# A change to a kernel

A Trainium2 kernel in raw Bass. Each change is traced through the code before it is run; then its result is given, and at the end why.

## The inputs

From the reference program:

~~~python
kernel_name = 'mk_metaformer_d1_conv_nchw256_r4_01f3b1'
~~~

The reference program's inputs, by name, type and shape:

~~~text
x: float32 [8, 64, 32, 32]
L0_conv_Wqkv: float32 [192, 64]
L0_conv_bqkv: float32 [192]
L0_conv_Wout: float32 [64, 64]
L0_conv_bout: float32 [64]
L0_ffn_Wr: float32 [64, 8]
L0_ffn_br: float32 [8]
L0_ffn_W1: float32 [8, 64, 128]
L0_ffn_b1: float32 [8, 128]
L0_ffn_W2: float32 [8, 128, 64]
L0_ffn_b2: float32 [8, 64]
L0_ffn_gamma: float32 [64]
L0_ffn_beta: float32 [64]
~~~

## The kernel

This version passes the check below. Parts that the changes do not touch are left out, as marked.

~~~python
from contextlib import ExitStack
import concourse.bass as bass
from concourse import mybir
from concourse.alu_op_type import AluOpType as ALU
F32 = mybir.dt.float32
F16 = mybir.dt.float16
BF16 = mybir.dt.bfloat16
U32 = mybir.dt.uint32
ACT = mybir.ActivationFunctionType
AX_X = mybir.AxisListType.X
P = 128
B, C, N = 8, 64, 1024
NP = B // 2
CH = N // P
G2 = 2 * CH
HALF = N // 2
HEADS = 8
D = C // HEADS
E, F = 8, 128
TOP = 2
RSQRT = 13.314428630185905
RS_A0, RS_A1, RS_A2, RS_A3 = -3.0727744284785232, 1.6324990948619877, 2.8033168883754556, 4.4108093219280375
CAPACITY = float(-(-(B * N * 5 // 4) // E))
# ... lines 24 to 38 left out
def build_program(nc, x_tok, x_cha, small, w12, consts, constb, out):
    with ExitStack() as ctx:
        def sb(name, shape, dt=F32):
            return ctx.enter_context(nc.sbuf_tensor(name, shape, dt))
        def sem(name):
            return ctx.enter_context(nc.semaphore(name))
# ... lines 45 to 48 left out
        XT = sb("XT", [P, NP, N])
        X = sb("X", [P, NP, N])
        T = sb("T", [P, NP, N])
        UT = sb("UT", [P, NP, CH, P + 2])
        U = sb("U", [P, NP, N])
        SQ = sb("SQ", [P, 2, N])
# ... lines 55 to 59 left out
        ZS, V, OUT = U, XT, XT
        w1f = SQ[:, 0, :]
# ... lines 62 to 71 left out
        p1s = sb("p1s", [P, 2, 2, C])
# ... lines 73 to 81 left out
        cbs = sb("cbs", [P, B])
# ... lines 83 to 86 left out
        r2 = sb("r2", [P, NP, G2])
# ... lines 88 to 90 left out
        R3 = sb("R3", [P, 2, 3, G2], BF16)
        RR = sb("RR", [3 * G2, 2, P], BF16)
        sw = sb("sw", [P, NP * P])
        wrbd = sb("wrbd", [P, 32])
# ... lines 95 to 101 stand in the diff
        rsm = sb("rsm", [P, 8, B])
        m8 = sb("m8", [P, B, 8])
        i8 = sb("i8", [P, B, 8], U32)
        wk = sb("wk", [P, B, TOP])
        w1g = sb("w1g", [P, 2, TOP, 2, 2, F], F16)
        w2g = sb("w2g", [P, 2, 2, TOP, C])
        iota = sb("iota", [P, E])
        i8f = sb("i8f", [P, TOP, B])
        hot = sb("hot", [P, TOP, B * E])
        hb = sb("hb", [P, 3, B * E])
        b1s = sb("b1s", [P, TOP, B])
        wz = sb("wz", [P, HALF], BF16)
# ... lines 114 to 117 left out
        def w(name, p0=0, p1=P):
            a, b = OFF_W[name]
            return wsm[p0:p1, a:b]
        def cf(name, p0=0, p1=P):
            a, b = OFF_C[name]
            return cst[p0:p1, a:b]
        def cb(name, p0=0, p1=P):
            a, b = OFF_B[name]
            return cstb[p0:p1, a:b]
        def moments(i):
            src = small_bank[0][:, 0:HALF].rearrange("p (g r) -> p g r", r=32)
# ... lines 129 to 137 left out
        pA = ctx.enter_context(nc.psum_tensor("pA", [P, N], F32))
        pB = ctx.enter_context(nc.psum_tensor("pB", [P, N], F32))
        pC = ctx.enter_context(nc.psum_tensor("pC", [P, N], F32))
        pS = ctx.enter_context(nc.psum_tensor("pS", [P, HALF], F32))
        pM = ctx.enter_context(nc.psum_tensor("pM", [P, HALF], F32))
        ut, tt = pA, pA
        cv = [[pC[:, 0:HALF], pC[:, HALF:N]], [pS[:, :], pB[:, HALF:N]]] * 2
        rb = [[pB[:, HALF:N], pA[:, HALF:N]], [pS[:, :], pM[:, :]], [pC[:, 0:HALF], pC[:, HALF:N]], [pS[:, :], pM[:, :]]]
# ... lines 146 to 154 left out
        ps_aw = pB[:, 0:HALF]
        ps_b1, ps_mt, ps_cb = ps_p1, ps_vb, [q[:, 388:392] for q in small_bank]
        ps_w1 = [pM[:, :], pB[:, HALF:N]]
        ps_w2 = [pC[:, 0:HALF // 2], pC[:, HALF:HALF + HALF // 2]]
        ps_st, ps_sc = pM, [pS, pB]
# ... lines 160 to 166 stand in the diff
        s_xh = [[sem(f"s_xh{p}{h}") for h in range(2)] for p in range(2)]
        s_x = [sem(f"s_x{p}") for p in range(NP)]
        s_ut = [sem(f"s_ut{p}") for p in range(NP)]
# ... lines 170 to 178 stand in the diff
        def split3(engine, link, b, n, src, done):
            to = slice(b, b + n)
            link(engine.tensor_copy(R3[:, to, 0, :], src))
            engine.tensor_tensor(rd[:, to, :], src, R3[:, to, 0, :], ALU.subtract)
            link(engine.tensor_tensor(R3[:, to, 1, :], src, R3[:, to, 0, :], ALU.subtract))
            engine.tensor_tensor(R3[:, to, 2, :], rd[:, to, :], R3[:, to, 1, :], ALU.subtract).then_inc(done, 1)
        def add_residual(engine, queue, p, h):
            queue.wait_ge(s["vv"], 2 * p + h + 1)
            queue.wait_ge(s["tbeta"], p + 1)
            cols = slice(h * HALF, (h + 1) * HALF)
            engine.tensor_tensor(OUT[:, p, cols], V[:, p, cols], T[:, p, cols], ALU.add).then_inc(s_fin[2 * p + h], 1)
        @block.sync
        def _(sp):
# ... lines 192 to 200 left out
            for b in range(2):
                cols = slice(b * HALF, (b + 1) * HALF)
                for half, src, done in ((0, HI, s["hi"]), (1, LO, s["lo"])):
                    sp.wait_ge(done, b + 1)
                    for h in range(2):
                        sp.dma_start(ST[half * C:(half + 1) * C, b, h * HALF:(h + 1) * HALF],
                                     src[h * C:(h + 1) * C, 0, cols]).then_inc(s_st[b], 16)
            for p in range(1, NP):
                for half, src, done in ((0, HI, s["hi"]), (1, LO, s["lo"])):
                    sp.wait_ge(done, 2 * p + 2)
                    for h in range(2):
                        sp.dma_start(ST[half * C:(half + 1) * C, 2 * p:2 * p + 2, h * HALF:(h + 1) * HALF],
                                     src[h * C:(h + 1) * C, p, :].rearrange("c (b n) -> c b n", b=2)
                                     ).then_inc(s_st[p + 1], 16)
# ... lines 215 to 221 stand in the diff
                sp.wait_ge(s_out[p], 64)
        @block.scalar
        def _(act):
            for p in range(2):
                act.dma_start(XT[:, p, HALF:N], x_tok[:, p, HALF:N]).then_inc(s_xh[p][1], 16)
            act.dma_start(cst[:, :], consts).then_inc(s_cst, 16)
            for part, done in ((0, s_w1), (1, s_w2)):
                for h in range(2):
                    act.dma_start(w12_sb[h * C:(h + 1) * C, part * HALF:(part + 1) * HALF],
                                  w12[part * C:(part + 1) * C, h * HALF:(h + 1) * HALF]).then_inc(done, 16)
            act.dma_start(cstb[:, :], constb).then_inc(s_cstb, 16)
            for p in range(NP):
                for b in range(2):
                    act.dma_start(X[C:P, p, b * HALF:(b + 1) * HALF],
                                  x_cha[b * C:(b + 1) * C, p, HALF:N]).then_inc(s_x[p], 16)
            def evac_gram(g):
                act.wait_ge(s["gram"], g + 1)
                nc.scalar.copy(Gs[:, g, :], ps_g[g]).then_inc(s["gs"], 1)
            def evac_u(p):
                act.wait_ge(s["tb"], p + 1)
                nc.scalar.copy(U[:, p, :], ut[:, :]).then_inc(s["u"], 1)
            def softmax_exp(g):
                act.wait_ge(s["sms"], g + 1)
# ... lines 245 to 247 left out
                last.then_inc(s["exs"], 1)
            def evac_b1(g):
                act.wait_ge(s["b1"], g + 1)
                nc.scalar.copy(B1s[:, g, :, :], ps_b1[g]).then_inc(s["b1s"], 1)
            def evac_mt(g):
                act.wait_ge(s["mt"], g + 1)
                nc.scalar.copy(MTs[:, 2 * g:2 * g + 2, :], ps_mt[g]).then_inc(s["mts"], 1)
            def split_w1(h):
                act.wait_ge(s["w1p"], h + 1)
                src = ps_w1[h].rearrange("p (e f) -> p e f", f=F)
                e = slice(h * E // 2, (h + 1) * E // 2)
                nc.scalar.mul(w1hl[:, e, 0, :], src, S_W).then_inc(s["w1h"], 1)
                nc.scalar.mul(w1f[:, h * HALF:(h + 1) * HALF], ps_w1[h], S_W).then_inc(s["w1f"], 1)
            def evac_scores(p):
                act.wait_ge(s["st"], p + 1)
                if p >= 2:
                    act.wait_ge(s["sc"], p - 1)
# ... lines 265 to 269 left out
            def square_t(p, b):
                act.wait_ge(s["t"], 2 * p + b + 1)
                cols = slice(b * HALF, (b + 1) * HALF)
                nc.scalar.activation(UF[:, p, cols], T[:, p, cols], ACT.Square).then_inc(s["sq2"], 1)
            def round_hi(p, b):
                act.wait_ge(s_uf[2 * p + b], 1)
                cols = slice(b * HALF, (b + 1) * HALF)
                nc.scalar.copy(HI[:, p, cols], UF[:, p, cols]).then_inc(s["hi"], 1)
            def add_beta(p):
                nc.scalar.activation(T[:, p, :], T[:, p, :], ACT.Identity, bias=w("beta")).then_inc(s["tbeta"], 1)
            act.wait_ge(s["wcp"], 1)
# ... lines 281 to 284 left out
            act.wait_ge(s["sqz"], 1)
            for h in range(2):
                nc.scalar.copy(wrbd[h * C:(h + 1) * C, h * E:(h + 1) * E],
                               ps_aw[h * C:(h + 1) * C, 3 * C:3 * C + E]).then_inc(s["wrd"], 1)
            nc.scalar.copy(wvc[:, :], ps_aw[:, 300:300 + C]).then_inc(s["wcv"], 1)
            act.wait_ge(s["bvz"], 1)
            act.wait_ge(s_wsm, 16)
            for b in range(2):
                nc.scalar.copy(bvbd[b * C:(b + 1) * C, b:b + 1], w("bv", b * C, (b + 1) * C)).then_inc(s["bvd"], 1)
# ... lines 294 to 309 left out
            for b in range(2):
                square_t(1, b)
            evac_scores(0)
            evac_scores(1)
# ... lines 314 to 330 stand in the diff
            def first_expert(k, b):
                act.wait_ge(s["top"], 1)
                return nc.scalar.value_load(i8[0:1, b, k:k + 1], min_val=0, max_val=E - 1)
            def square_last(b):
                act.wait_ge(s["mm2"], TOP * NP - 1 + b)
                cols = slice(b * HALF, (b + 1) * HALF)
                nc.scalar.activation(SQ[:, 1, cols], y_ps[:, cols], ACT.Square,
                                     bias=c2[:, B - 2 + b:B - 1 + b]).then_inc(s["sq3"], 1)
# ... lines 339 to 342 left out
            def evac_z_last():
                act.wait_ge(s["gc"], 1)
                nc.scalar.activation(ZS[:, NP - 1, HALF:N], y_ps[:, HALF:N], ACT.Identity, bias=gc2[:, :],
                                     scale=w("gamma")).then_inc(s["zs"], 1)
            def gelu_bias(p, k, b):
                if p == 0:
                    return w("b1T")[:, bass.ds(first_expert(k, b), 1)]
                act.wait_ge(s["b1d"], TOP)
                return b1s[:, k, 2 * p + b:2 * p + b + 1]
            def gelu(step, i):
                bias = gelu_bias(*unit(step, i))
                act.wait_ge(s["mm1"], 2 * step + i + 1)
                if step >= 2:
                    act.wait_ge(s["mm2"], step - 1)
                nc.scalar.activation(H[:, step % 2, i, :], h_ps[i][:, :], ACT.Gelu, bias=bias,
                                     scale=1.0 / (S_U * S_W)).then_inc(s["gelu"], 1)
            def square_z(p):
                act.wait_ge(s["mm2"], TOP * (p + 1))
                act.wait_ge(s["c2d"], 1)
                if p >= 2:
                    act.wait_ge(s["row3"], p - 1)
                for n, b in enumerate((1, 0)):
                    if n:
                        act.wait_ge(s["zs"], 2 * p + 1)
                    cols = slice(b * HALF, (b + 1) * HALF)
                    nc.scalar.activation(SQ[:, p % 2, cols], y_ps[:, cols], ACT.Square,
                                         bias=c2[:, 2 * p + b:2 * p + b + 1]).then_inc(s["sq3"], 1)
            def evac_rows3(p):
                act.wait_ge(s["row3"], p + 1)
# ... lines 372 to 402 stand in the diff
            def link(ins):
                count[0] += 1
                ins.then_inc(s["pool"], 1)
                pool.wait_ge(s["pool"], count[0])
            nc.gpsimd.memset(wz[:, :], 1.0).then_inc(s["wz"], 1)
            nc.gpsimd.memset(UT[:, :, :, 0:P + 2:P + 1], 1.0).then_inc(s["ones"], 1)
            nc.gpsimd.memset(bvbd[:, :], 0.0).then_inc(s["bvz"], 1)
            def low(p, b):
                pool.wait_ge(s["hi"], 2 * p + b + 1)
                cols = slice(b * HALF, (b + 1) * HALF)
                nc.gpsimd.tensor_tensor(LO[:, p, cols], UF[:, p, cols], HI[:, p, cols],
                                        ALU.subtract).then_inc(s["lo"], 1)
            def low_w1(h):
                pool.wait_ge(s["w1f"], h + 1)
                e = slice(h * E // 2, (h + 1) * E // 2)
                nc.gpsimd.tensor_tensor(w1hl[:, e, 1, :],
                                        w1f[:, h * HALF:(h + 1) * HALF].rearrange("p (e f) -> p e f", f=F),
                                        w1hl[:, e, 0, :], ALU.subtract).then_inc(s["w1l"], 1)
            def load_expert(p, k, b):
                return nc.gpsimd.value_load(i8[0:1, 2 * p + b, k:k + 1], min_val=0, max_val=E - 1)
            def gather_w1(p, k, b, expert):
                if p >= 2:
                    pool.wait_ge(s["mm1"], 2 * TOP * (p - 1))
                nc.gpsimd.tensor_copy(w1g[:, p % 2, k, b, :, :], w1hl[:, bass.ds(expert, 1), :, :]).then_inc(s["w1g"], 1)
            def load_experts(p):
                pool.wait_ge(s["top"], min(p + 1, 3))
# ... lines 429 to 433 left out
            def gather_w2(p, experts):
                if p >= 2:
                    pool.wait_ge(s["mm2"], TOP * (p - 1))
                for k in range(TOP):
                    for b in range(2):
                        nc.gpsimd.tensor_tensor(w2g[:, p % 2, b, k, :], w2c[:, bass.ds(experts[k][b] * C, C)],
                                                wk[:, 2 * p + b, k:k + 1].broadcast_to([P, C]),
                                                ALU.mult).then_inc(s["g2"], 1)
            def root_last(b):
                pool.wait_ge(s["mh"], 1)
                pool.wait_ge(s["red3"], NP + b)
                cols = slice(b * G2 // 2, (b + 1) * G2 // 2)
                nc.gpsimd.tensor_tensor(r3[:, NP - 1, cols], v3[:, NP - 1, cols],
                                        mhalf[:, 0:1].broadcast_to([P, G2 // 2]), ALU.pow).then_inc(s["pow3"], 1)
# ... lines 448 to 454 stand in the diff
            pool.wait_ge(s["sqz"], 2)
            pool.wait_ge(s["iota"], E)
            for h in range(2):
                nc.gpsimd.memset(wrbd[h * C:(h + 1) * C, 2 * E + h:2 * E + h + 1], C ** -0.5).then_inc(s["wrz"], 1)
# ... lines 459 to 467 stand in the diff
            low(0, 0)
            low(0, 1)
            pool.wait_ge(s["top"], 1)
            pool.wait_ge(s["w1h"], 2)
            pool.wait_ge(s["w1l"], 2)
            pool.wait_ge(s["w2v"], 2)
            experts = [[0, 0], [0, 0]]
            for b in range(2):
                experts[1][b] = load_expert(0, 1, b)
# ... lines 477 to 486 stand in the diff
                low(p, 0)
                low(p, 1)
            for p in range(NP):
# ... lines 490 to 504 left out
        def _(dve):
            count = [0]
            def link(ins, between=None):
                count[0] += 1
                ins.then_inc(s["dve"], 1)
                if between:
                    between()
                dve.wait_ge(s["dve"], count[0])
            def rsqrt(v, m, out, done, between=None, at=0):
# ... lines 514 to 524 left out
                nc.vector.scalar_tensor_tensor(out=out, in0=t, scalar=RS_A3, in1=y, op0=ALU.add,
                                               op1=ALU.mult).then_inc(done, 1)
# ... lines 527 to 534 left out
            def rstd1(p, n, between=None):
                cols = slice(p * G2, (p + n) * G2)
# ... lines 537 to 562 left out
            def att_scores(g):
                dve.wait_ge(s["s_ps"], g + 1)
                link(nc.vector.tensor_tensor(sm[:, g, :, :], vbs[:, g, 1, :, :], ps_s[g], ALU.add))
                nc.vector.tensor_reduce(nmx[:, g, :], sm[:, g, :, :], AX_X, ALU.max, negate=True).then_inc(s["sms"], 1)
            def att_probs(g):
                dve.wait_ge(s["exs"], g + 1)
                link(nc.vector.reciprocal(ssum[:, g, 1, :], ssum[:, g, 0, :]))
                nc.vector.tensor_tensor(A[:, g, :, :], Ex[:, g, :, :],
                                        ssum[:, g, 1, :].unsqueeze(2).broadcast_to([P, 2, C]),
                                        ALU.mult).then_inc(s["a_sb"], 1)
            def att_bias(g):
                dve.wait_ge(s["mts"], g + 1)
                nc.vector.tensor_tensor(cbs[:, 4 * g:4 * g + 4], w("bout").broadcast_to([P, 4]), ps_cb[g],
                                        ALU.add).then_inc(s["cbs"], 1)
            def residual1(p, batches=(0, 1)):
                dve.wait_ge(s["cbs"], p // 2 + 1)
                dve.wait_ge(s_x[p], 64)
                for b in batches:
                    cols, i = slice(b * HALF, (b + 1) * HALF), 2 * p + b
                    dve.wait_ge(s["conv"], i + 1)
                    nc.vector.scalar_tensor_tensor(out=T[:, p, cols], in0=cv[p][b], scalar=cbs[:, i:i + 1],
                                                   in1=X[:, p, cols], op0=ALU.add, op1=ALU.add).then_inc(s["t"], 1)
            def turned_stats(p, b):
                dve.wait_ge(s["tt"], 2 * (p - NP // 2) + b + 1)
# ... lines 587 to 589 left out
                last.then_inc(s["bt"], 1)
            def squared_stats():
                dve.wait_ge(s["sc"], 2)
                dve.wait_ge(s["msq"], 1)
                nc.vector.tensor_tensor(square_sums(bst2, 0, 2), moments(1), msq[:, :].rearrange("p (g h) -> p g h", h=2),
                                        ALU.subtract).then_inc(s["bt"], 1)
            def rstd2():
                dve.wait_ge(s["bt"], NP + 1)
                dve.wait_ge(s["pow1"], NP // 2)
                link(nc.vector.tensor_scalar(v2[:, :].rearrange("p (k h) -> p k h", h=2), square_sums(bst2, 0, NP),
                                             RSQRT / (C * S_U ** 2), RSQRT * EPS_T / S_U ** 2, ALU.mult, ALU.add))
                rsqrt(v2[:, :], NP * G2, r2[:, :, :].rearrange("p n k -> p (n k)"), s["pow2"])
# ... lines 602 to 618 stand in the diff
                dve.wait_ge(s["rb"], i + 1)
                cols = slice(b * HALF, (b + 1) * HALF)
                nc.vector.tensor_tensor(UF[:, p, cols], T[:, p, cols], rb[p][b], ALU.mult).then_inc(s_uf[i], 1)
            for p in range(2):
                for j in range(CH):
# ... lines 624 to 649 left out
            turned_stats(3, 0)
            squared_stats()
            turned_stats(3, 1)
# ... lines 653 to 678 stand in the diff
            def indices(i):
                return nc.vector.max_index(i8[:, i, :], m8[:, i, :], rout[:, 3, i * E:(i + 1) * E])
            largest(0)
            link(largest(1), lambda: (largest(2), largest(3)))
            indices(0)
            indices(1).then_inc(s["top"], 1)
            for i in range(4, B):
                last = largest(i)
            link(last)
# ... lines 688 to 694 stand in the diff
            link(nc.vector.reduce_sum(rsm[:, 0, :], be(rx[:, 1, 0:B * E]), AX_X))
            link(nc.vector.tensor_scalar(rsm[:, 1, :], rsm[:, 0, :], E / 2.0, None, ALU.subtract))
# ... lines 697 to 710 stand in the diff
            dve.wait_ge(s["top"], 3)
            dve.wait_ge(s["iota"], E)
            for k in range(TOP):
                last = nc.vector.tensor_copy(i8f[:, k, :], i8[:, :, k])
            link(last)
            for k in range(TOP):
                last = nc.vector.tensor_tensor(be(hot[:, k, :]), iota[:, :].unsqueeze(1).broadcast_to([P, B, E]),
# ... lines 718 to 723 left out
            for k in range(TOP):
                nc.vector.reduce_sum(b1s[:, k, :], be(hb[:, k, :]), AX_X).then_inc(s["b1d"], 1)
            dve.wait_ge(s["wkd"], 1)
            dve.wait_ge(s["b1d"], TOP)
            for k in range(TOP):
                last = nc.vector.tensor_tensor(be(hb[:, k, :]), be(hot[:, k, :]), over_e(wk[:, :, k]), ALU.mult)
            link(last)
            link(nc.vector.tensor_tensor(hb[:, 2, :], hb[:, 0, :], hb[:, 1, :], ALU.add))
# ... lines 732 to 739 stand in the diff
                dve.wait_ge(s["mm2"], TOP * (p + 1))
                for b in range(2):
                    if b:
                        dve.wait_ge(s["sq3"], 2 * p + 1)
                    cols, i = slice(b * HALF, (b + 1) * HALF), 2 * p + b
                    nc.vector.tensor_scalar(ZS[:, p, cols], y_ps[:, cols], c2[:, i:i + 1], w("gamma"),
                                            ALU.add, ALU.mult).then_inc(s["zs"], 1)
            def rstd3(p):
                dve.wait_ge(s["mom3"], p + 1)
                pm = moments_of(pM)
                nc.vector.tensor_scalar(by_half(v3[:, p, :]), pm[:, 0], RSQRT, RSQRT * EPS_T, ALU.mult,
                                        ALU.add).then_inc(s["red3"], 1)
                dve.wait_ge(s["red3"], p + 1)
                if p == 0:
                    dve.wait_ge(s["pow2"], 1)
                else:
                    dve.wait_ge(s["pow3"], p)
                rsqrt(v3[:, p, :], G2, r3[:, p, :], s["pow3"])
# ... lines 758 to 762 left out
            def scale_z(p, h):
                dve.wait_ge(s["rb3"], 2 * p + h + 1)
                cols = slice(h * HALF, (h + 1) * HALF)
                nc.vector.tensor_tensor(V[:, p, cols], ZS[:, p, cols], rb3[p][h], ALU.mult).then_inc(s["vv"], 1)
            def evac_z_first():
                dve.wait_ge(s["sq3"], 2 * NP - 1)
                nc.vector.tensor_scalar(ZS[:, NP - 1, 0:HALF], y_ps[:, 0:HALF], c2[:, B - 2:B - 1], w("gamma"),
                                        ALU.add, ALU.mult).then_inc(s["zs"], 1)
            def variance_last(b):
                dve.wait_ge(s["mom3"], NP + b)
                nc.vector.tensor_scalar(v3[:, NP - 1, b * G2 // 2:(b + 1) * G2 // 2].rearrange("p (q r) -> p q r", r=2),
                                        ps_last[b].rearrange("p (q r) -> p q r", r=32)[:, :, 0:2], 1.0, EPS_T,
# ... lines 775 to 784 stand in the diff
            scale_z(NP - 2, 0)
            scale_z(NP - 2, 1)
            variance_last(1)
            add_residual(nc.vector, dve, NP - 2, 0)
            add_residual(nc.vector, dve, NP - 2, 1)
            scale_z(NP - 1, 0)
# ... lines 791 to 794 left out
        def _(pe):
            mm = nc.tensor.matmul
            def half(ap, b):
                return ap[b * C:(b + 1) * C]
            def gram(p):
                g, l = p // 2, p % 2
                pe.wait_ge(s["ones"], 1)
# ... lines 802 to 807 left out
                if l:
                    last.then_inc(s["gram"], 1)
            def transpose_u(p):
# ... lines 811 to 814 left out
                    last = nc.tensor.transpose(ut[:, j * P:(j + 1) * P], UT[:, p, j, 1:P + 1], cf("ident"))
                last.then_inc(s["tb"], 1)
            def att_p1(g):
                pe.wait_ge(s["gs"], g + 1)
# ... lines 819 to 825 left out
                last.then_inc(s["p1"], 1)
# ... lines 827 to 852 left out
            def conv(p, b):
# ... lines 854 to 870 left out
                    last = nc.tensor.transpose(tt[:, j * P:(j + 1) * P], T[:, p, j * P:(j + 1) * P], cf("ident"))
                last.then_inc(s["tt"], 1)
            def scores(p):
# ... lines 874 to 884 left out
                if p >= NP // 2:
                    last.then_inc(s["st"], 1)
            def squares(p):
                pe.wait_ge(s["sq2"], 2 * p + 2)
# ... lines 889 to 892 left out
                last.then_inc(s["st"], 1)
            def turn_scores(p):
                pe.wait_ge(s["sr"], p + 1)
                pe.wait_ge(s["cbs"], p // 2 + 1)
                pe.wait_ge(s["mts"], p // 2 + 1)
# ... lines 898 to 901 left out
                    last = nc.tensor.transpose(ps_sc[p // 2][:, at:at + P], SR[:, p % 2, b * P:(b + 1) * P], cf("ident"))
                last.then_inc(s["sc"], 1)
# ... lines 904 to 910 left out
                    last = nc.tensor.transpose(bank[:, k * P:(k + 1) * P], rw[:, k * P:(k + 1) * P], cf("ident"))
                last.then_inc(done, 1)
            def turn(dst, l):
                return nc.tensor.transpose(dst, R3[:, l, :, :].rearrange("p k g -> p (k g)"), cb("identb"))
            def spread(dst, j0, n, p):
                for k in range(n):
                    j = j0 + k
                    last = mm(dst[:, k * P:(k + 1) * P], cb("sel")[0:3 * G2, j * P:(j + 1) * P],
                              RR[:, p % 2, :], start=True, stop=True)
                return last
            def spread2(p, b):
                pe.wait_ge(s["pow2"], 1)
                if p == 0:
# ... lines 924 to 930 stand in the diff
                else:
                    pe.wait_ge(s_uf[2 + b], 1)
                for k in range(CH // 2):
                    for h in range(2):
                        i = 2 * (b * CH // 2 + k) + h
# ... lines 936 to 953 stand in the diff
                    pe.wait_ge(s["vv"], min(2 * p + h, 2 * NP - 4))
                spread(rb3[p][h], h * CH // 2, CH // 2, p).then_inc(s["rb3"], 1)
            def centre_w1():
                pe.wait_ge(s_w1, 32)
                pe.wait_ge(s["wcv"], 1)
# ... lines 959 to 972 stand in the diff
                    mm(pM[:, :], wz[:, 0:P], wz[:, :], start=True, stop=True)
            warm_up(20)
            pe.wait_ge(s_cst, 16)
            pe.wait_ge(s_wsm, 16)
            mm(ps_aw[:, 0:3 * C + E], cf("cen2"), w("wT"), start=True, stop=True)
            mm(ps_aw[:, 260:260 + E], cf("cen2"), w("b2T"), start=True, stop=True)
# ... lines 979 to 981 left out
            last.then_inc(s["wcp"], 1)
# ... lines 983 to 1008 left out
            for b in range(2):
                conv(3, b)
# ... lines 1011 to 1013 left out
            turn_t(2, 1)
            turn_scores(0)
            turn_t(3, 0)
# ... lines 1017 to 1036 stand in the diff
                pe.wait_ge(s["top"], 1)
                expert = nc.tensor.value_load(i8[0:1, b, 0:1], min_val=0, max_val=E - 1)
                pe.wait_ge(s_st[b], 64)
                for a in range(2):
                    for h in range(2):
                        cols = slice(h * HALF, (h + 1) * HALF)
                        last = mm(h_ps[b][:, cols], w1hl[:, bass.ds(expert, 1), a, :], ST[:, b, cols],
                                  start=(a == 0), stop=(a == 1))
                last.then_inc(s["mm1"], 1)
            def up(step, i):
                p, k, b = unit(step, i)
                pe.wait_ge(s["w1g"], 2 * (TOP * p + k) + b - 1)
                pe.wait_ge(s["gelu"], 2 * (step - 1) + i + 1)
                for n, (a, src, done) in enumerate(((0, HI, s["hi"]), (1, HI, s["hi"]), (0, LO, s["lo"]))):
                    if k == 0 and n != 1:
                        pe.wait_ge(done, 2 * p + b + 1)
                    for h in range(2):
                        last = mm(h_ps[i][:, h * HALF:(h + 1) * HALF],
                                  w1g[h * C:(h + 1) * C, p % 2, k, b, a, :],
# ... lines 1056 to 1070 stand in the diff
            def down(step, i):
                p, k, b = unit(step, i)
                pe.wait_ge(s["gelu"], 2 * step + i + 1)
                pe.wait_ge(s["g2"], 2 * (TOP * p + k) + b + 1)
                for h in range(2):
                    last = mm(half(y_ps[:, b * HALF:(b + 1) * HALF], h), w2g[:, p % 2, b, k, :],
                              H[:, step % 2, i, h * HALF:(h + 1) * HALF],
# ... lines 1078 to 1080 left out
            def rows3(p):
# ... lines 1082 to 1084 left out
                else:
                    pe.wait_ge(s_uf[6], 1)
                    pe.wait_ge(s_uf[7], 1)
                moment_rows(pM, 0, SQ[:, p % 2, :]).then_inc(s["row3"], 1)
# ... lines 1089 to 1096 left out
            def rows_last(b):
# ... lines 1098 to 1100 left out
                for q in range(4):
                    last = mm(ps_last[b][32 * q:32 * (q + 1), :], cf("mean2"),
                              SQ[:, 1, b * HALF + q * P:b * HALF + (q + 1) * P], start=True, stop=True)
                last.then_inc(s["row3"], 1)
# ... lines 1105 to 1110 stand in the diff
                    for h in range(2):
                        i = b * G2 // 2 + 2 * k + h
                        last = mm(half(rb3[NP - 1][b][:, k * P:(k + 1) * P], h),
                                  r3[:, NP - 1, i:i + 1].broadcast_to([P, C]), cf("ident"), start=True, stop=True)
                last.then_inc(s["rb3"], 1)
# ... lines 1116 to 1124 stand in the diff
            for b in range(2):
                up(2, b)
            for b in range(2):
                spread2(3, b)
            for step in range(3, TOP * NP):
                q, odd = (step - 5) // TOP, step % TOP
# ... lines 1131 to 1145 left out
                if not odd and step >= 4:
                    turn3((step - 4) // TOP)
            down(TOP * NP - 1, 0)
            turn3(NP - 2)
            rows_last(0)
            down(TOP * NP - 1, 1)
            columns_last(0)
            spread3(NP - 2, 0)
# ... lines 1154 to 1160 stand in the diff
    import ml_dtypes
    import numpy as np
    import concourse.bacc as bacc
    from concourse.bass_utils import run_bass_kernel_spmd
# ... lines 1165 to 1196 left out
    sel = np.zeros((P, CH, P), np.float32)
# ... lines 1198 to 1214 left out
~~~

## The check

Each version is built for the chip and then run in the instruction-level simulator with its race detector on. The run must end, and the outputs must be finite and agree with the reference within bounds. A version can fail by a data race, a semaphore race, a deadlock, NaN or inf, wrong values, a read of memory that it has not written, or a refusal by the build. The simulator fills memory that was never written with NaN and refuses most reads of bytes that still belong to an earlier tile. The race detector takes semaphore waits and drains, with what follows from them, as order. Queue order serves between TensorE's matmuls and transposes, except in the row-tile case below; on another engine it does not order a compute instruction's write after an earlier compute instruction's read, whatever the distance. It also counts as data races, when nothing orders them, two engines on one PSUM bank and 32-partition quadrant, reads included; two matmuls from different row tiles of one tiling mode into one bank and quadrant; and two Pool instructions in which different Q7 cores both read or both write the same 16 partitions, the cores being counted from each operand's start partition. A wait on an engine's compute instruction covers its earlier compute instructions. Most reads of SBUF or PSUM bytes last written under another tensor's name are refused, padding included.

## Change 1, to the kernel above

~~~diff
--- before.py
+++ after.py
@@ -95,7 +95,8 @@
         sqbd = sb("sqbd", [P, 32])
         msq = sb("msq", [P, 2 * G2])
         SR = sb("SR", [P, 2, 2 * P])
-        brz = sb("brz", [P, 2 * P])
+        brz = sb("brz", [P, B * E])
+        ssw = sb("ssw", [P, B * E])
         ones_m = sb("ones_m", [P, P])
         rout = sb("rout", [P, 4, B * E])
         rx = sb("rx", [P, 2, (E + 1) * B])
@@ -160,7 +161,8 @@
         ps_rt3 = [pS[0:3 * G2, 0:P // 2].bitcast(BF16)] * (NP - 1)
         rb3 = [[pS[:, :], pS[:, :]]] * (NP - 2) + [[pS[:, :], pB[:, HALF:N]], [pA[:, 0:HALF], pA[:, HALF:N]]]
         ps_last = [pM[:, 0:P], pB[:, 0:P]]
-        ps_lg = [pM, pA[:, 0:HALF]]
+        ps_lg = pM[:, 0:B * E]
+        px = [pB[:, i * B * E:(i + 1) * B * E] for i in range(3)]
         s_cst, s_cstb, s_wsm, s_w1, s_w2 = sem("s_cst"), sem("s_cstb"), sem("s_wsm"), sem("s_w1"), sem("s_w2")
         s_uf = [sem(f"s_uf{i}") for i in range(B)]
         s_xt = [sem(f"s_xt{p}") for p in range(NP)]
@@ -170,9 +172,9 @@
         s_fin = [sem(f"s_fin{i}") for i in range(2 * NP)]
         s_st = [sem(f"s_st{p}") for p in range(NP + 1)]
         s_out = [sem(f"s_out{p}") for p in range(NP)]
-        names = ("ones wz iota onesm brzz brz wrz wrd w1f wcp wcv bvz bvd gram gs tb u p1 p1s s_ps sms exs a_sb b1 b1s mt mts "
-                 "cbs conv t mh gc sq2 sqz msq st sr w1p w1h w1l w2p w2v pow1 tt bt sc red2 pow2 rb hi lo lgm lg lr rexp1 rexp2 "
-                 "half_tanh rx1 rx2 rx3 wkd top w1g "
+        names = ("ones wz iota onesm brz wrz wrd w1f wcp wcv bvz bvd gram gs tb u p1 p1s s_ps sms exs a_sb b1 b1s mt mts "
+                 "cbs conv t mh gc sq2 sqz msq st sr w1p w1h w1l w2p w2v pow1 tt bt sc red2 pow2 rb hi lo lg rexp1 rexp2 "
+                 "ssw half_tanh rx1 rx2 rx3 wkd top w1g "
                  "g2 b1d c2d mm1 gelu mm2 zs sq3 row3 rw3 mom3 red3 pow3 s3 rt3 rr3 rb3 vv tbeta dve pool").split()
         s = {n: sem("s_" + n) for n in names}
         block = ctx.enter_context(nc.Block())
@@ -215,7 +217,7 @@
             for p in range(NP):
                 for b in range(2):
                     sp.wait_ge(s_fin[2 * p + b], 1)
-                    for h in range(2 if p < NP - 1 else 1):
+                    for h in range(2 if p < NP - 2 else 1):
                         sp.dma_start(out[b * C:(b + 1) * C, p, h * HALF:(h + 1) * HALF],
                                      OUT[h * C:(h + 1) * C, p, b * HALF:(b + 1) * HALF]).then_inc(s_out[p], 16)
             for p in range(NP):
@@ -314,17 +316,16 @@
             square_means()
             evac_scores(2)
             evac_scores(3)
-            round_hi(0, 0)
-            act.wait_ge(s["rx1"], 1)
-            nc.scalar.activation(rout[:, 2, :], rout[:, 1, :], ACT.Exp).then_inc(s["rexp1"], 1)
-            round_hi(0, 1)
             act.wait_ge(s["w2p"], 1)
             for h in range(2):
                 nc.scalar.copy(w2c[:, h * HALF // 2:(h + 1) * HALF // 2], ps_w2[h]).then_inc(s["w2v"], 1)
+            round_hi(0, 0)
+            act.wait_ge(s["rx1"], 1)
+            nc.scalar.activation(px[0], rout[:, 1, :], ACT.Exp).then_inc(s["rexp1"], 1)
+            round_hi(0, 1)
             nc.scalar.activation(gtab[:, :], w("bout"), ACT.Gelu)
             act.wait_ge(s["rx2"], 1)
             nc.scalar.activation(rx[:, 1, :], rx[:, 0, :], ACT.Tanh, scale=0.5).then_inc(s["rexp2"], 1)
-            round_hi(1, 0)
             def half_tanh():
                 act.wait_ge(s["rx3"], 1)
                 nc.scalar.activation(rsm[:, 7, :], rsm[:, 6, :], ACT.Tanh, scale=0.5).then_inc(s["half_tanh"], 1)
@@ -372,31 +373,39 @@
                 if p >= 2:
                     act.wait_ge(s["mom3"], p - 1)
                 nc.scalar.copy(RW[:, p % 2, 0:HALF // 2], pM[:, 0:HALF // 2]).then_inc(s["rw3"], 1)
-            for step in range(TOP * NP):
+            gelu(0, 0)
+            half_tanh()
+            gelu(0, 1)
+            gelu(1, 0)
+            round_hi(1, 0)
+            gelu(1, 1)
+            round_hi(1, 1)
+            for b in range(2):
+                round_hi(2, b)
+            square_z(0)
+            for i in range(2):
+                gelu(2, i)
+            for b in range(2):
+                round_hi(3, b)
+            for step in range(3, TOP * NP):
                 p, k = step // TOP, step % TOP
-                if k == 1 and p >= 1:
+                if k == 1 and p >= 2:
                     square_z(p - 1)
                 gelu(step, 0)
-                if k == 1 and p >= 1:
+                if k == 1:
                     evac_rows3(p - 1)
-                if step == 0:
-                    half_tanh()
                 gelu(step, 1)
-                if step == 0:
-                    round_hi(1, 1)
-                elif step + 1 < NP:
-                    for b in range(2):
-                        round_hi(step + 1, b)
-                if k == 1:
-                    add_beta(p)
+                if step != TOP * NP - 2:
+                    add_beta(min(step - 3, 3))
             for b in range(2):
                 square_last(b)
                 evac_rows_last(b)
             evac_z_last()
-            for b in range(2):
-                act.wait_ge(s_fin[2 * NP - 2 + b], 1)
-                act.dma_start(out[b * C:(b + 1) * C, NP - 1, HALF:N],
-                              OUT[C:P, NP - 1, b * HALF:(b + 1) * HALF]).then_inc(s_out[NP - 1], 16)
+            for p in range(NP - 2, NP):
+                for b in range(2):
+                    act.wait_ge(s_fin[2 * p + b], 1)
+                    act.dma_start(out[b * C:(b + 1) * C, p, HALF:N],
+                                  OUT[C:P, p, b * HALF:(b + 1) * HALF]).then_inc(s_out[p], 16)
         @block.gpsimd
         def _(pool):
             count = [0]
@@ -448,7 +457,6 @@
             nc.gpsimd.memset(wrbd[:, :], 0.0).then_inc(s["sqz"], 1)
             nc.gpsimd.memset(sqbd[:, :], 0.0).then_inc(s["sqz"], 1)
             nc.gpsimd.memset(mhalf[:, :], -0.5).then_inc(s["mh"], 1)
-            nc.gpsimd.memset(brz[:, :], 0.0).then_inc(s["brzz"], 1)
             nc.gpsimd.memset(ones_m[:, :], 1.0 / (S_U * N)).then_inc(s["onesm"], 1)
             for e in range(E):
                 nc.gpsimd.memset(iota[:, e:e + 1], float(e)).then_inc(s["iota"], 1)
@@ -459,9 +467,8 @@
                 nc.gpsimd.memset(sqbd[h * C:(h + 1) * C, 2 * E + 2 + h:2 * E + 3 + h], 1.0).then_inc(s["wrz"], 1)
                 pool.wait_ge(s["wrz"], 2 * h + 2)
             pool.wait_ge(s_wsm, 16)
-            pool.wait_ge(s["brzz"], 1)
-            nc.gpsimd.tensor_copy(brz[:, :].rearrange("p (b k e) -> p b k e", b=4, e=E)[:, :, 0, :],
-                                  w("br").unsqueeze(1).broadcast_to([P, 4, E])).then_inc(s["brz"], 1)
+            nc.gpsimd.tensor_copy(brz[:, :].rearrange("p (b e) -> p b e", e=E),
+                                  w("br").unsqueeze(1).broadcast_to([P, B, E])).then_inc(s["brz"], 1)
             pool.wait_ge(s["a_sb"], 1)
             low_w1(0)
             low_w1(1)
@@ -477,10 +484,10 @@
                 gather_w1(0, 1, b, experts[1][b])
             for b in range(2):
                 experts[0][b] = load_expert(0, 0, b)
-            low(1, 0)
             pool.wait_ge(s["wkd"], 1)
             gather_w2(0, experts)
             experts = load_experts(1)
+            low(1, 0)
             low(1, 1)
             gather_w2(1, experts)
             for p in range(2, NP):
@@ -602,17 +609,15 @@
             def weigh_scores(g):
                 dve.wait_ge(s["sc"], 2 * g + 2)
                 dve.wait_ge(s["pow2"], 1)
-                for p in range(2 * g, 2 * g + 2):
-                    src = ps_sc[g][:, p % 2 * 2 * P:(p % 2 + 1) * 2 * P].rearrange("p (j r) -> p j r", r=32)[:, :, 0:2 * E]
-                    last = nc.vector.tensor_tensor(sw[:, p * P:(p + 1) * P].rearrange("p (j h e) -> p j h e", h=2, e=E),
-                                                   src.rearrange("p j (h e) -> p j h e", h=2),
-                                                   r2[:, p, :].rearrange("p (j h) -> p j h", h=2).unsqueeze(3)
-                                                   .broadcast_to([P, CH, 2, E]), ALU.mult)
-                last.then_inc(s["lgm"], 1)
-            def read_logits(g):
-                dve.wait_ge(s["lg"], g + 1)
-                return nc.vector.reduce_sum(rout[:, 0, 4 * g * E:(4 * g + 4) * E].rearrange("p (b e) -> p b e", e=E),
-                                            ps_lg[g][:, 0:2 * P].rearrange("p (b k e) -> p b e k", b=4, e=E),
+                src = ps_sc[g][:, 0:4 * P].rearrange("p (j r) -> p j r", r=32)[:, :, 0:2 * E]
+                link(nc.vector.tensor_tensor(
+                    sw[:, 2 * g * P:2 * (g + 1) * P].rearrange("p (j h e) -> p j h e", h=2, e=E),
+                    src.rearrange("p j (h e) -> p j h e", h=2),
+                    r2[:, 2 * g:2 * g + 2, :].rearrange("p n (j h) -> p (n j) h", h=2).unsqueeze(3)
+                    .broadcast_to([P, 2 * CH, 2, E]), ALU.mult))
+            def sum_scores(g):
+                return nc.vector.reduce_sum(ssw[:, 4 * g * E:4 * (g + 1) * E].rearrange("p (b e) -> p b e", e=E),
+                                            sw[:, 2 * g * P:2 * (g + 1) * P].rearrange("p (b k e) -> p b e k", b=4, e=E),
                                             AX_X)
             def normal2(p, b):
                 i = 2 * p + b
@@ -653,26 +658,27 @@
             rstd2()
             weigh_scores(0)
             weigh_scores(1)
+            for g in range(2):
+                last = sum_scores(g)
+            last.then_inc(s["ssw"], 1)
             normal2(0, 0)
-            read_logits(0).then_inc(s["lr"], 1)
-            link(read_logits(1))
-            dve.wait_ge(s["lr"], 1)
             def be(ap):
                 return ap.rearrange("p (b e) -> p b e", e=E)
             def over_e(ap):
                 return ap.unsqueeze(2).broadcast_to([P, B, E])
-            link(nc.vector.tensor_reduce(rsm[:, 0, :], be(rout[:, 0, :]), AX_X, ALU.max))
-            nc.vector.tensor_tensor(be(rout[:, 1, :]), be(rout[:, 0, :]), over_e(rsm[:, 0, :]),
+            dve.wait_ge(s["lg"], 1)
+            link(nc.vector.tensor_reduce(rsm[:, 0, :], be(ps_lg), AX_X, ALU.max))
+            nc.vector.tensor_tensor(be(rout[:, 1, :]), be(ps_lg), over_e(rsm[:, 0, :]),
                                     ALU.subtract).then_inc(s["rx1"], 1)
             normal2(0, 1)
             dve.wait_ge(s["rexp1"], 1)
-            link(nc.vector.reduce_sum(rsm[:, 1, :], be(rout[:, 2, :]), AX_X))
+            link(nc.vector.reduce_sum(rsm[:, 1, :], be(px[0]), AX_X))
             link(nc.vector.reciprocal(rsm[:, 2, :], rsm[:, 1, :]))
-            link(nc.vector.tensor_tensor(be(rout[:, 0, :]), be(rout[:, 2, :]), over_e(rsm[:, 2, :]), ALU.mult))
-            link(nc.vector.reduce_sum(rsm[:, 3, :], rout[:, 0, :].rearrange("p (b e) -> p e b", e=E), AX_X))
-            link(nc.vector.reciprocal(rsm[:, 4, :], rsm[:, 3, :]))
-            link(nc.vector.tensor_scalar(rsm[:, 5, :], rsm[:, 4, :], CAPACITY / N, 1.0, ALU.mult, ALU.min))
-            link(nc.vector.tensor_tensor(be(rout[:, 3, :]), be(rout[:, 0, :]),
+            link(nc.vector.tensor_tensor(be(px[1]), be(px[0]), over_e(rsm[:, 2, :]), ALU.mult))
+            link(nc.vector.reduce_sum(rsm[:, 3, :], px[1].rearrange("p (b e) -> p e b", e=E), AX_X))
+            link(nc.vector.reciprocal(px[2][:, 0:B], rsm[:, 3, :]))
+            link(nc.vector.tensor_scalar(rsm[:, 5, :], px[2][:, 0:B], CAPACITY / N, 1.0, ALU.mult, ALU.min))
+            link(nc.vector.tensor_tensor(be(rout[:, 3, :]), be(px[1]),
                                          rsm[:, 5, :].unsqueeze(1).broadcast_to([P, B, E]), ALU.mult))
             def largest(i):
                 return nc.vector.max(m8[:, i, :], rout[:, 3, i * E:(i + 1) * E])
@@ -688,7 +694,7 @@
             nc.vector.tensor_tensor(rx[:, 0, B * E:], m8[:, :, 1], m8[:, :, 0], ALU.subtract)
             nc.vector.tensor_tensor(be(rx[:, 0, 0:B * E]), be(rout[:, 3, :]),
                                     m8[:, :, 0:1].broadcast_to([P, B, E]), ALU.subtract).then_inc(s["rx2"], 1)
-            normal2(1, 0)
+            normal2(2, 0)
             dve.wait_ge(s["rexp2"], 1)
             link(nc.vector.tensor_scalar(rx[:, 0, :], rx[:, 1, :], -1.0, 1.0, ALU.mult, ALU.add))
             link(nc.vector.reciprocal(rx[:, 1, :], rx[:, 0, :]))
@@ -697,14 +703,14 @@
             link(nc.vector.reciprocal(rsm[:, 2, :], rsm[:, 1, :]))
             nc.vector.scalar_tensor_tensor(out=rsm[:, 6, :], in0=rx[:, 1, B * E:], scalar=1.0, in1=rsm[:, 2, :],
                                            op0=ALU.subtract, op1=ALU.mult).then_inc(s["rx3"], 1)
-            normal2(2, 0)
+            normal2(2, 1)
             dve.wait_ge(s["half_tanh"], 1)
             nc.vector.tensor_scalar(wk[:, :, 0], rsm[:, 7, :], -0.5, 0.5, ALU.mult, ALU.add)
             nc.vector.tensor_scalar(wk[:, :, 1], rsm[:, 7, :], 0.5, 0.5, ALU.mult, ALU.add).then_inc(s["wkd"], 1)
-            normal2(2, 1)
             indices(2)
             indices(3).then_inc(s["top"], 1)
-            normal2(1, 1)
+            for b in range(2):
+                normal2(1, b)
             for i in range(4, B):
                 last = indices(i)
             last.then_inc(s["top"], 1)
@@ -732,8 +738,6 @@
             link(nc.vector.tensor_tensor(be(hb[:, 0, :]), be(hb[:, 2, :]),
                                          b2c[:, :].unsqueeze(1).broadcast_to([P, B, E]), ALU.mult))
             nc.vector.reduce_sum(c2[:, :], be(hb[:, 0, :]), AX_X).then_inc(s["c2d"], 1)
-            normal2(3, 0)
-            normal2(3, 1)
             dve.wait_ge(s["c2d"], 1)
             nc.vector.tensor_tensor(gc2[:, :], c2[:, B - 1:B], w("gamma"), ALU.mult).then_inc(s["gc"], 1)
             def evac_z(p):
@@ -775,10 +779,14 @@
                                         ALU.mult, ALU.add).then_inc(s["red3"], 1)
             for p in range(NP - 1):
                 evac_z(p)
+                if p == 0:
+                    normal2(3, 0)
+                    normal2(3, 1)
+                else:
+                    scale_z(p - 1, 0)
+                rstd3(p)
                 if p >= 1:
-                    scale_z(p - 1, 0)
                     scale_z(p - 1, 1)
-                rstd3(p)
                 rows3(p)
             evac_z_first()
             variance_last(0)
@@ -924,7 +932,7 @@
                     pe.wait_ge(s["t"], 2 * NP)
                     pe.wait_ge(s["bt"], NP + 1)
                 elif p == 1:
-                    pe.wait_ge(s["lgm"], 1)
+                    pe.wait_ge(s["lg"], 1)
                     pe.wait_ge(s["rx1"], 1)
                 elif p == 2:
                     pe.wait_ge(s["w2v"], 2)
@@ -936,18 +944,14 @@
                         last = mm(half(rb[p][b][:, k * P:(k + 1) * P], h), r2[:, p, i:i + 1].broadcast_to([P, C]),
                                   cf("ident"), start=True, stop=True)
                 last.then_inc(s["rb"], 1)
-            def bias_logits(g):
+            def bias_logits():
                 pe.wait_ge(s["brz"], 1)
-                if g == 0:
-                    pe.wait_ge(s["sr"], NP)
-                else:
-                    pe.wait_ge(s["bt"], NP + 1)
-                mm(ps_lg[g][:, 0:2 * P], cf("ident"), brz[:, :], start=True, stop=False)
-            def logits(g):
-                cols = slice(2 * g * P, (2 * g + 2) * P)
-                pe.wait_ge(s["lgm"], g + 1)
+                pe.wait_ge(s["sr"], NP)
+                mm(ps_lg, cf("ident"), brz[:, :], start=True, stop=False)
+            def logits():
+                pe.wait_ge(s["ssw"], 1)
                 pe.wait_ge(s["onesm"], 1)
-                mm(ps_lg[g][:, 0:2 * P], ones_m[:, :], sw[:, cols], start=False, stop=True).then_inc(s["lg"], 1)
+                mm(ps_lg, ones_m[:, :], ssw[:, :], start=False, stop=True).then_inc(s["lg"], 1)
             def spread3(p, h):
                 pe.wait_ge(s["rr3"], p + 1)
                 if 2 * p + h >= 1:
@@ -959,14 +963,15 @@
                 for h in range(2):
                     mm(ps_w1[h], half(cf("cend"), h), half(w12_sb[:, 0:HALF], h), start=True,
                        stop=True).then_inc(s["w1p"], 1)
-            def centre_w2():
+            def centre_w2(part):
                 pe.wait_ge(s_w2, 32)
                 pe.wait_ge(s["t"], 2 * NP - 2)
-                for e in range(E // 2):
+                for e in range(part * E // 4, (part + 1) * E // 4):
                     for h in range(2):
                         last = mm(ps_w2[h][:, e * C:(e + 1) * C], half(w12_sb[:, HALF + e * F:HALF + (e + 1) * F], h),
                                   half(cf("cend"), h)[:, 0:C], start=True, stop=True)
-                last.then_inc(s["w2p"], 1)
+                if part:
+                    last.then_inc(s["w2p"], 1)
             def warm_up(n):
                 pe.wait_ge(s["wz"], 1)
                 for _ in range(n):
@@ -1017,20 +1022,19 @@
             turn_scores(1)
             turn_t(3, 1)
             scores(2)
+            centre_w2(0)
             turn_scores(2)
             scores(3)
+            centre_w2(1)
             turn_scores(3)
-            bias_logits(0)
-            bias_logits(1)
+            bias_logits()
             spread2(0, 0)
-            logits(0)
-            logits(1)
+            logits()
             spread2(0, 1)
-            centre_w2()
+            for b in range(2):
+                spread2(2, b)
             for b in range(2):
                 spread2(1, b)
-            for b in range(2):
-                spread2(2, b)
             pe.wait_ge(s["w1h"], 2)
             pe.wait_ge(s["w1l"], 2)
             def first_up(b):
@@ -1056,15 +1060,14 @@
                                   src[h * C:(h + 1) * C, p, b * HALF:(b + 1) * HALF],
                                   start=(n == 0), stop=(n == 2))
                 last.then_inc(s["mm1"], 1)
-            def residual3(p):
-                if p == 0:
-                    pe.wait_ge(s_uf[4], 1)
-                    pe.wait_ge(s_uf[5], 1)
+            def residual3(p, batches=(0, 1)):
                 if p >= 1:
                     pe.wait_ge(s["zs"], 2 * p)
                     pe.wait_ge(s["sq3"], 2 * p)
-                pe.wait_ge(s_st[p + 1 if p else 1], 64)
-                for b in range(2):
+                for b in batches:
+                    if p == 0:
+                        pe.wait_ge(s_uf[4 + b], 1)
+                    pe.wait_ge(s_st[p + 1 if p else b], 64)
                     for h in range(2):
                         mm(half(y_ps[:, b * HALF:(b + 1) * HALF], h), cb("cenr"),
                            ST[:, 2 * p + b, h * HALF:(h + 1) * HALF], start=True, stop=False)
@@ -1105,6 +1108,9 @@
             def columns_last(b):
                 pe.wait_ge(s["rw3"], NP + b)
                 nc.tensor.transpose(ps_last[b], RW[:, 1, b * P:(b + 1) * P], cf("ident")).then_inc(s["mom3"], 1)
+            def keep_awake(n):
+                for _ in range(n):
+                    mm(pM[:, :], cb("identb"), cb("sel")[:, 0:HALF], start=True, stop=True)
             def spread_last(b):
                 pe.wait_ge(s["pow3"], NP + b)
                 for k in range(CH // 2):
@@ -1116,9 +1122,10 @@
             for b in range(2):
                 first_up(b)
             up(1, 0)
-            residual3(0)
+            residual3(0, (0,))
             down(0, 0)
             up(1, 1)
+            residual3(0, (1,))
             down(0, 1)
             for b in range(2):
                 down(1, b)
@@ -1154,7 +1161,9 @@
             spread3(NP - 2, 1)
             rows_last(1)
             columns_last(1)
+            keep_awake(2)
             spread_last(0)
+            keep_awake(3)
             spread_last(1)
 def kernel(x, L0_conv_Wqkv, L0_conv_bqkv, L0_conv_Wout, L0_conv_bout, L0_ffn_Wr, L0_ffn_br, L0_ffn_W1, L0_ffn_b1,
            L0_ffn_W2, L0_ffn_b2, L0_ffn_gamma, L0_ffn_beta):
~~~

### Trace

1. Hunks in order.
- SBUF: `brz` shrinks to 64 columns; `ssw` is added.
- PSUM names: `ps_lg` becomes `pM[:, 0:64]`; `px` is three 64-column slices of pB's first bank.
- Semaphores: brzz, lgm and lr go; ssw comes.
- Sync and scalar outputs: the second half of pair 2 moves to the ACT queue.
- ACT: the w2c copies come before round_hi(0,0); the Exp writes `px[0]`; the step loop is unrolled, and add_beta and square_z(0) move.
- Pool: the brz memset goes; low(1,0) moves.
- DVE: weigh_scores is merged, sum_scores is new, the router uses `px`, and the normal2 order becomes 0,0; 0,1; 2,0; 2,1; 1,0; 1,1, with pair 3 after evac_z(0). rstd3 moves between the two scale_z calls.
- PE: one logits pair, centre_w2 split, spread2 order 0,2,1,3, residual3 per batch, and `keep_awake` writing all of pM.

2. Does `ssw` carry the same sum? The merged multiply has 16 j, 2 h and 8 e: 256 columns of `sw`, with r2's (n j) merging at stride 2. `link` waits before `sum_scores`, which reduces 8 k values for each of 4 batches. `ssw` has 64 columns, both halves written before `s["ssw"]` reaches 1, and `logits` waits for that. `brz` is written in full by one copy of `w("br")`, so the dropped memset is not missed. The identity matmul adds the bias once per column.

3. Is pM free for `ps_lg`? `pe.wait_ge(s["sr"], NP)` covers the four score evacuations. spread2(0,0), between the two logits matmuls, writes pB's second bank, so the accumulation group stays intact. spread2(1,*) into pS and pM waits lg and rx1, and rx1 follows both weigh_scores calls and the DVE reads of `ps_lg`.

4. Does `px` collide in pB's first bank? weigh_scores(1) reads it, its link precedes rx1, and ACT waits rx1 before the Exp. DVE waits rexp1 before reading. Each DVE instruction has one PSUM input, and the fp32 writes to PSUM are legal. PE's first_up waits top at 1, which follows linked reads of `px`; after turn_scores(3) only the two logits matmuls into pM and spread2 into pB's second bank, pA, pC, pS and pM come before it. No PE access meets `px`.

5. Do the rb counts still match? PE increments in the order (0,0)=1, (0,1)=2, (2,0)=3, (2,1)=4, (1,0)=5, (1,1)=6, (3,*)=7 and 8. normal2(2,0) waits 5 and normal2(2,1) waits 6, more than they need. normal2(1,0) waits only 3, but DVE has already passed 6, so its bank is written.

6. Does the early w2p wait lock? centre_w2 needs t at 6 and s_w2. `evac_scores(3)` stands before the w2p wait, and PE reaches part 1 after scores(3). pC was read by residual1(2), which t at 6 covers. spread2(2,*) waits w2v. This part runs through.

7. Does the unrolled ACT order lock? gelu(0,0) needs mm1 at 1, from first_up(0). half_tanh needs rx3, which needs only rb 5 and rexp2. gelu(1,1) follows round_hi(1,0), which waits uf[2], set by DVE after wkd. square_z(0) needs mm2 at 2 from down(1,1), which PE issues before up(2,*); its second half needs zs 1 from evac_z(0), and evac_z(0)'s second half needs sq3 1, given first. round_hi(3,*) waits uf[6] and uf[7]; normal2(3,*) waits rb 7 and 8, which PE gives after up(2,1), needing gelu 4 and lo 4. Pool gives lo 4 after hi 4, set by round_hi(1,1). No cycle on the printed lines.

8. add_beta indices: step 3 gives 0, step 4 gives 1, step 5 gives 2, step 6 is skipped, step 7 gives 3. T of each pair was read by normal2 before, since ACT waited the matching s_uf. tbeta counts 1 to 4 in pair order.

9. residual3(0,(0,)) waits uf[4] and s_st[0]; the second call waits uf[5] and s_st[1]. Both precede the matching down. Outputs: sync and ACT each give 32 to s_out[2] and s_out[3], so 64 is met. rstd3(p) before scale_z(p-1,1) needs mom3 p+1; spread3(p,0) needs rr3 of p, which follows in any case. The PE lines of the middle steps are left out, and no printed wait closes a cycle.

10. `keep_awake` writes `pM[:, :]`, 512 columns on 128 partitions, from identb and sel, both in constb. It has no wait. `ps_last[0]` is `pM[:, 0:P]`: `columns_last(0)` transposes into it, and DVE's `variance_last(0)` reads it after mom3 reaches 4, giving red3 = 4. Is that read finished before `keep_awake(2)`?

11. PE after columns_last(0): spread3(2,0), spread3(2,1), rows_last(1), columns_last(1), keep_awake(2). The spread3 waits are rr3 at 3 and vv at `min(2 * p + h, 2 * NP - 4)`, that is 4 for both. vv 4 is scale_z(1,1), which DVE issues in the loop before evac_z_first and variance_last(0); vv 5 comes after it, but nobody on PE waits for 5. columns_last(1) waits rw3 at 5, an ACT evacuation, which follows square_last(1) and not DVE's variance. The printed part of rows_last(1) writes pB's first bank; its opening lines are left out, and its bank does not call for pM's reader.

12. The wait that covers red3 4 is in spread_last(0): pow3 at NP, from Pool's root_last(0), which waits `s["red3"], NP + b`. It stands after keep_awake(2). The second call, keep_awake(3), is covered by it. Before the change, PE's next pM access after columns_last(0) did not exist, so no PE wait was needed. The Trainium skill's PSUM page says that a TensorE write and a VectorE read on one bank and quadrant at once collide, so semaphore order by bank is required. Here the write can overlap the read, and can also overwrite the variance.

13. Weighing: the router, the reorderings and the counts close. The remaining fault is keep_awake(2) in pM against variance_last(0)'s read, unordered on the printed lines; only an unseen wait in rows_last could close it. The forecast is a data race reported on pM.

Verdict before the run: it fails with a data race (chance of passing: 29 in 100).

### Result

The version failed with a data race.

~~~text
PsumBankConflict: PSUM bank conflict (core 0): PE WRITE(pM) and the earlier DVE READ(pM) both use PSUM bank 7, partitions 0-31, and nothing orders them: the earlier instruction is DVE instruction #207 and engine PE is only synchronized with DVE instructions through #205.
Prior Instruction I-1226 : DVE TensorScalarPtr wait:S[s_mom3]>=4 out=[dt.float32@v3_set+48:[[64, 128], [1, 8]]] in=[dt.float32@pM_set:[[512, 128], [32, 4], [1, 2]], 1, 0.00001] op0=AluOpType.mult reverse0=False op1=AluOpType.add reverse1=False apply_transpose=False is_tensor_scalar_addr=False is_scalar_tensor_tensor=False is_tensor_tensor_scan=False negate_second_output=False  update:S[s_red3]++1
Current Instruction I-2010 :  PE Matmult out=[dt.float32@pM_set:[[512, 128], [1, 512]]] in=[dt.bfloat16@cstb_set:[[1216, 128], [1, 512]], dt.bfloat16@cstb_set+1024:[[1216, 128], [1, 128]]] start_tensor_calc=True stop_tensor_calc=True tile_size=(128, 128) tile_position=(0, 0) 
~~~

## Trying a fix

Steps 10 to 12 found it: the PE write of pM, bank 7, is keep_awake(2); DVE instruction #207 is variance_last(0), waiting s_mom3 at 4. PE is synchronized with DVE only through #205. The write needs a wait for red3 at NP, which that read raises.

~~~diff
--- before.py
+++ after.py
@@ -1162,4 +1162,5 @@
             rows_last(1)
             columns_last(1)
+            pe.wait_ge(s["red3"], NP)
             keep_awake(2)
             spread_last(0)
~~~

The three rstd3 calls give red3 3 and variance_last(0) gives 4, so the wait covers the read. It needs mom3 4 from columns_last(0), which PE issues earlier, so no cycle arises. The later increment to 5 is DVE's own and follows the counted ones, as Pool's existing wait already allows. keep_awake(3) comes after this wait, and variance_last(1) reads pB. A hidden fault in the last lines is the remaining risk. Chance of passing: 90 in 100.

The patched version passed the check.

The patched version passed, though it was not run on a chip. The wait cures the fault. The fillers of `keep_awake(2)` can no longer run beside the DVE read, only after it; this adds little order, as `spread_last(0)` waits on the same read through pow3 right afterwards. "The write needs a wait for red3 at NP" is too narrow: pow3 at NP, set after red3 4, would order it too.

## Why change 1 failed

A TensorE write into a PSUM bank and quadrant must be ordered, by TensorE's waits and what follows from them, after the last access of each other engine there. Before the change, PE wrote nothing to pM after `columns_last(0)`, so no PE wait had to cover the read in `variance_last(0)`.

The Trainium skill's PSUM page says that such an overlap raises `PSUM_COLLISION` and mostly spoils the colliding read. On a chip the dummy product could also replace the sums first (not run).

The trace in hindsight. The forecast was right, by the right cause. Steps 10 to 12 decided it, and they hold: the pair, the reach of the printed PE waits, and the place of the covering one.

Step 11 left the opening lines of `rows_last` open; the message settles that they carry no wait that covers the read. Step 13's "only an unseen wait in rows_last could close it" is too narrow: `evac_rows_last` on ACT is left out too, and a wait for DVE in it would have reached PE through rw3. The message rules that out as well. Steps 7 and 9 lean on left-out PE lines for the absence of a cycle. The patched version, one added wait away from the failing one, ran to its end with those reorderings and the router's new PSUM slices in place.

To carry over. When filler matmuls are added to keep TensorE busy, list the last access of each other engine to the PSUM bank and quadrants they write, and check that TensorE waits before them cover it, directly or through another engine; a wait a few lines later protects only the later call.
